# A change to a kernel

A Trainium2 kernel in raw Bass. Each change is traced through the code before it is run; then its result is given, and at the end why.

## The inputs

From the reference program:

~~~python
kernel_name = 'mk_sandwich_d1_jaxref_r4_72d827'
_drawn_inputs = setup_inputs
def setup_inputs(seed: int=0):
    np.random.seed(seed)
    _w = jnp.asarray
    def _L0_attn_setup():
        import jax, jax.numpy as jnp
        import numpy as np
        D_MODEL = 256
        NUM_HEADS = 16
        D_H = D_MODEL // NUM_HEADS
        BATCH, SEQ = (4, 512)
        key = jax.random.key(seed)
        kx, kq, kk, kv, ko = jax.random.split(key, 5)
        sigma = (2.0 / (D_MODEL + D_MODEL)) ** 0.5
        def trunc(k):
            return jax.random.truncated_normal(k, -3.0, 3.0, (D_MODEL, D_MODEL), dtype=jnp.float32) * sigma
        return {'x': jax.random.normal(kx, (BATCH, SEQ, D_MODEL), dtype=jnp.float32), 'Wq': trunc(kq), 'Wk': trunc(kk), 'Wv': trunc(kv), 'Wo': trunc(ko)}
    _L0_attn_in = _L0_attn_setup()
    def _L0_ffn_setup():
        import jax, jax.numpy as jnp
        import numpy as np
        ALPHA = 1.702
        LIMIT = 7.0
        TOP_K = 2
        key = jax.random.key(seed)
        ks = jax.random.split(key, 4)
        B, S, H, E, I = (2, 256, 256, 8, 512)
        return {'hidden_states': jax.random.normal(ks[0], (B, S, H), jnp.float32), 'router_weight': jax.random.normal(ks[1], (E, H), jnp.float32), 'router_bias': jnp.zeros((E,), jnp.float32), 'gate_up_proj': jax.random.normal(ks[2], (E, H, 2 * I), jnp.float32) * 0.02, 'gate_up_bias': jnp.zeros((E, 2 * I), jnp.float32), 'down_proj': jax.random.normal(ks[3], (E, I, H), jnp.float32) * 0.02, 'down_bias': jnp.zeros((E, H), jnp.float32)}
    _L0_ffn_in = _L0_ffn_setup()
    _d = {'L0_attn_x': _L0_attn_in['x'], 'L0_attn_Wq': _L0_attn_in['Wq'], 'L0_attn_Wk': _L0_attn_in['Wk'], 'L0_attn_Wv': _L0_attn_in['Wv'], 'L0_attn_Wo': _L0_attn_in['Wo'], 'L0_ffn_router_weight': _L0_ffn_in['router_weight'], 'L0_ffn_router_bias': _L0_ffn_in['router_bias'], 'L0_ffn_gate_up_proj': _L0_ffn_in['gate_up_proj'], 'L0_ffn_gate_up_bias': _L0_ffn_in['gate_up_bias'], 'L0_ffn_down_proj': _L0_ffn_in['down_proj'], 'L0_ffn_down_bias': _L0_ffn_in['down_bias']}
    _x0 = _d['L0_attn_x']
    _d['L0_attn_x'] = jax.random.normal(jax.random.fold_in(jax.random.key(seed), 1), (8, 1024, 256), dtype=_x0.dtype)
    del _x0
    return _d
def setup_inputs(seed=0):
    import zlib
    import numpy as np
    out = dict(_drawn_inputs(seed))
    spreads = {'L0_ffn_router_bias': (0.0, 0.486),
     'L0_ffn_gate_up_bias': (0.0, 0.1),
     'L0_ffn_down_bias': (0.0, 0.1)}
    factors = {}
    for name, (base, spread) in spreads.items():
        noise = np.random.default_rng([zlib.crc32(name.encode()), seed]).standard_normal(out[name].shape)
        drawn = base * np.exp(spread * noise) if base else spread * noise
        out[name] = jnp.asarray(drawn.astype(out[name].dtype))
    for name, factor in factors.items():
        out[name] = (out[name] * factor).astype(out[name].dtype)
    return out
~~~

## The kernel

This version passes the check below. Parts that the changes do not touch are left out, as marked.

~~~python
from contextlib import ExitStack
import concourse.bass as bass
from concourse import mybir
ALU = mybir.AluOpType
ACT = mybir.ActivationFunctionType
AX = mybir.AxisListType
F32 = mybir.dt.float32
BF16 = mybir.dt.bfloat16
I32 = mybir.dt.int32
U32 = mybir.dt.uint32
P = 128
QUAD = 32
B, S, D = 8, 1024, 256
T = B * S
H, DH = 16, 16
KT = D // P
HALF = 512
NB = HALF // P
SB = S // P
PARTS = 3
# ... lines 21 to 26 left out
MASKED = -1.0e30
ROWS = 6 * DH
ROWS_M = ROWS + 2
ROW = D + 5
REGION = T + P
TILES = T * TOPK // P + E
# ... lines 33 to 51 stand in the diff
    def on(self, instruction):
        instruction.then_inc(self.sem, 1)
        self.n += 1
    def wait(self, engine):
        engine.wait_ge(self.sem, self.start + self.n)
# ... lines 57 to 63 stand in the diff
    EXPC = [(j, q0 := max(j * P, bank * HALF), (bank + 1) * HALF - q0)
            for bank in range(2) for j in range(SB) if j * P < (bank + 1) * HALF]
    NM, NE = len(MAXC), len(EXPC)
    FIRST = sum(q0 < HALF for j, q0, w in EXPC)
    RS, RE, RP, RJ = 3, 3, 16, 4
# ... lines 69 to 72 left out
    PAIRS, PER = T // 256, 4
    WIDE = 2 * P
    HEAD_SLOTS = NM // 4
# ... lines 76 to 81 stand in the diff
    GROUPS = [range(PER * b, PER * b + PER) for b in range(B - 1)] + [range(LATE, LATE + 2), range(LATE + 2, PAIRS)]
    G_AT = [C_AT[pairs[-1]] for pairs in GROUPS]
# ... lines 84 to 87 left out
    SLOTS = range(A_AT[0] - 6, max(S_AT) + 2)
    MOMENTS = [(r, k) for slot, k, r in sorted((C_AT[r] + 3 + 6 * k, k, r) for r in range(PAIRS) for k in range(2))]
    def groups_due(steady, late, slot):
        return [n for n, start in enumerate(G_AT) if start + (steady if n in STEADY else late) == slot]
    def pairs_due(early, steady, slot):
# ... lines 93 to 98 stand in the diff
        def sb(name, shape, dt=F32):
            return ctx.enter_context(nc.sbuf_tensor(name, shape, dt))
        def sem(name):
            return ctx.enter_context(nc.semaphore(name))
        space, w_dn, b_dn, b_gu, gate_up_bias, down, down_bias = expert_weights
        w_qk = space[:, 0:1024].rearrange("p (k n) -> p k n", k=KT)
        w_v = space[:, 1024:1536].rearrange("p (k n) -> p k n", k=KT)
        ax = space[:, 1536:2560].rearrange("p (u c d) -> p u c d", u=2, c=2)
        xn = space[:, 2560:3072].rearrange("p (c d) -> p c d", c=2)
        xn_t = space[:, 3072:4096].rearrange("p (u k t) -> p u k t", u=2, k=KT)
        rest = space[:, 4096:5120].rearrange("p (m w t) -> p m w t", m=2, w=2)
        parts = space[:, 5120:8192].bitcast(BF16).rearrange("p (u z m t) -> p u z m t", u=2, z=PARTS, m=4)
        vout = space[:, 8192:10240].rearrange("p (u s c h d) -> p u s c h d", u=2, s=4, c=2, h=4)
        qs = sb("qs", [P, SETS * 4, S], BF16)
        ks = sb("ks", [P, SETS * 4, S], BF16)
# ... lines 114 to 118 left out
        pw = sb("pw", [P, RP, HALF])
        ot = sb("ot", [P, 2, HALF])
# ... lines 121 to 126 stand in the diff
        a_minus = sb("a_minus", [P, 2, 2])
        a_rstd = sb("a_rstd", [P, 2, 2])
        a_shift = sb("a_shift", [P, 2, 2])
        w_o = sb("w_o", [P, KT, D])
# ... lines 131 to 135 left out
        cx = sb("c_x", [P, 2, 2, D])
# ... lines 137 to 170 left out
        ps_s = ctx.enter_context(nc.psum_tensor("ps_s", [P, RS, HALF], F32))
        ps_e = ctx.enter_context(nc.psum_tensor("ps_e", [P, RE, HALF], F32))
        ps_o = ctx.enter_context(nc.psum_tensor("ps_o", [P, HALF], F32))
        ps_w = ctx.enter_context(nc.psum_tensor("ps_w", [P, HALF], F32))
        rows_tile = ps_s[0:2 * SB, RS - 1, 0:P // 2].bitcast(BF16)
        loads, v_loads = ([sem(f"{n}{s}") for s in range(SETS)] for n in ("loads", "v_loads"))
        rows_in, ones, carried = sem("rows_in"), sem("b_ones"), sem("b_carried")
        s_scores, s_cmax, s_rmax, s_mhi, s_mlo = (sem("s_" + n) for n in ("scores", "cmax", "rmax", "mhi", "mlo"))
        rows_ps, rows_sb = sem("rows_ps"), sem("rows_sb")
        e_scores, e_done, pv_done, cut_done = sem("e_scores"), sem("e_done"), sem("pv_done"), sem("cut_done")
        o_copied, blank_set, acc_zero = sem("o_copied"), sem("blank_set"), sem("acc_zero")
# ... lines 182 to 187 stand in the diff
        qk_out = [sem(f"qk_out{u}") for u in range(2)]
        v_out = [sem(f"v_out{u}") for u in range(2)]
        c_weights_in = sem("c_weights_in")
        o_loads = [sem(f"o_loads{u}") for u in range(2)]
        den_in, rd_out, rd_loads, cx_in = ([sem(f"{n}{u}") for u in range(2)] for n in ("den_in", "rd_out", "rd_loads", "cx_in"))
        c_den, c_on, c_w, c_raw, c_st, c_agg, c_varred, c_negated, c_rooted, c_shifted = (sem("c_" + n) for n in (
            "den", "on", "w", "raw", "st", "agg", "var", "neg", "root", "shift"))
        c_yn, c_x1, c_hn, c_tps, c_ht, c_r, c_lg, c_top, c_ix = (sem("c_" + n) for n in (
            "yn", "x1", "hn", "tps", "ht", "r", "lg", "top", "ix"))
        g_ex_in, g_ex, g_at, g_hot, g_sel, g_k, g_pos, g_base, g_total, g_rtotal, g_row, g_prod, g_slot_f, g_slots = (sem("g_" + n) for n in (
            "ex_in", "ex", "at", "hot", "sel", "k", "pos", "base", "total", "rtotal", "row", "prod", "slot_f", "slots"))
        x1_out = [sem(f"x1_out{u}") for u in range(2)]
        scattered = [sem(f"scattered{u}") for u in range(2)]
        base_set, sel_set, zero_at_ready, zeros_out, chain = (sem("g_" + n) for n in ("base_set", "sel_set", "zero_at", "zeros", "chain"))
        qk_v = qk_parts.rearrange("b w m z (f d h) t -> b w m f z d (h t)", f=2, h=4)
        x_v = x.rearrange("b (j c p) d -> (b j) p c d", c=2, p=P)
        x1_v = x1.rearrange("(n c p) d -> n p c d", c=2, p=P)
# ... lines 205 to 210 stand in the diff
            b, first = GROUPS[g][0] // PER, GROUPS[g][0] % PER * 2
            return b % 2, first, len(GROUPS[g]) * 2
        def scatters_before(b):
            return sum(2 * PER * TOPK for e in range(b % 2, b, 2))
        block = ctx.enter_context(nc.Block())
# ... lines 216 to 234 stand in the diff
            sp.dma_start(w_o[:], wo_t.rearrange("(k p) n -> p k n", p=P)).then_inc(c_weights_in, 16)
# ... lines 236 to 238 left out
            sp.dma_start(acc[0:P], blank[:, 0:D]).then_inc(acc_zero, 16)
            sp.dma_start(xs[DUMMY:DUMMY + SPARE * P].rearrange("(c p) d -> p c d", p=P),
# ... lines 241 to 265 stand in the diff
                    u, b, j = r % 2, r // PER, r % PER
                    sp.wait_ge(c_den, r + 1)
                    sp.dma_start(rden[r].rearrange("h (c t) -> (h c) t", c=P // H), den[:, u]).then_inc(rd_out[u], 16)
                for r in due(C_AT, -5, g):
# ... lines 270 to 273 left out
                    for t in range(KT):
# ... lines 275 to 280 stand in the diff
                        sp.wait_ge(qk_out[u], ((quad + 2) // 4 + 1) * PER // 2 * Q_STORES * 16)
                    sp.wait_ge(e_done, quad * NE * 4)
                    load_heads(quad + 2)
                if 0 <= quad < QUADS and c == 6:
                    sp.wait_ge(o_copied, 2 * quad + 1)
                    sp.dma_start(o_t[quad, :, 0:HALF], ot[:, 0]).then_inc(o_out[0], 16)
                if 0 < quad <= QUADS and c == 2:
                    sp.wait_ge(o_copied, 2 * quad)
                    sp.dma_start(o_t[quad - 1, :, HALF:S], ot[:, 1]).then_inc(o_out[1], 16)
                    if quad + 2 < QUADS:
                        for u in range(2):
                            sp.wait_ge(v_out[u], ((quad + 2) // 4 + 1) * PER // 2 * 16)
# ... lines 293 to 309 left out
                if g == NE * 27:
# ... lines 311 to 316 left out
                    sp.dma_start(b_gu.rearrange("p e m -> p (e m)"), gate_up_bias).then_inc(biases_in, 16)
                    sp.dma_start(b_dn.rearrange("p e d -> p (e d)"),
                                 down_bias.rearrange("(a e) d -> a (e d)", a=1).broadcast_to([P, E * D])).then_inc(biases_in, 16)
# ... lines 320 to 322 left out
            for e in range(E):
                row = sp.value_load(zero_at[0:1, e:e + 1], min_val=0, max_val=E * REGION - P)
                sp.dma_start(xs[bass.ds(row, P), :], blank[:, 0:ROW]).then_inc(zeros_out, 16)
            for u in range(2):
                sp.wait_ge(x1_out[u], PAIRS // 2 * 16)
# ... lines 328 to 330 left out
        @block.gpsimd
        def _(pool):
# ... lines 333 to 346 stand in the diff
                    pool.wait_ge(e_done, g * 4 + 4)
                    diagonal = pw[:, at:at + 4, 0:P]
                    pool.affine_select(diagonal, diagonal, [[0, 4], [1, P]], ALU.is_ge, 0.0, base=0,
# ... lines 350 to 355 left out
                if part == 2 and 1 <= head <= HEADS:
# ... lines 357 to 359 left out
                    pool.dma_start(qs[ROWS:ROWS_M, slot], mrow[:]).then_inc(rows_in, 16)
# ... lines 361 to 410 left out
        def _(dve):
            dve.memset(vout, 1.0).then_inc(v_ones, 1)
            for sel in sels.values():
                dve.memset(sel[:], 0.0).then_inc(sel_set, 1)
# ... lines 415 to 420 stand in the diff
                par = head % 2
# ... lines 422 to 428 left out
                else:
                    dve.reduce_max(dst, ps_s[:, m % RS, 0:w], AX.X).then_inc(s_cmax, 1)
# ... lines 431 to 438 left out
            def remainder(a, m):
                u, n = a % 2, 2 * a + m
                bank = ps_s[:, m] if a < EARLY else ps_w[:]
# ... lines 442 to 448 stand in the diff
                rows = slice(first, first + tiles)
                mine = h[:, half, rows]
                if q == 0:
# ... lines 452 to 456 left out
                    dve.tensor_copy(at_f[:, 0:tiles], top_at[:, half, rows, 0:TOPK]).then_inc(g_at, 1)
# ... lines 458 to 500 left out
            for g in SLOTS:
                for s in range(4):
# ... lines 503 to 514 left out
                    if s == 1:
                        for n in groups_due(22, 19, g):
                            choose(n, 1)
# ... lines 518 to 528 stand in the diff
                            if r >= 1:
                                dve.wait_ge(c_agg, MOMENTS.index((r - 1, 0)) + 1)
                            for t in range(2):
                                last = dve.bn_stats(c_stats[:, 0, t], y[:, r % 2, t])
# ... lines 533 to 617 left out
        def _(act):
            act.preload_act_table(ACT.Exp)
            act.wait_ge(v_ones, 1)
            def exponential(g, s):
                quad, c = divmod(g, NE)
# ... lines 623 to 627 left out
                act.activation(pw[:, n % RP, 0:w], ps_e[:, n % RE, 0:w], ACT.Exp, scale=SCALE).then_inc(e_done, 1)
            def high(n):
# ... lines 630 to 632 left out
                act.activation(mpart[:, 0], rmax[:, n % 2], ACT.Copy).then_inc(s_mhi, 1)
            def head_out(quad, k):
                act.wait_ge(pv_done, quad * NE + (FIRST if k == 0 else NE))
                if quad >= 1:
                    act.wait_ge(o_out[k], quad * 16)
                act.activation(ot[:, k], ps_o[:], ACT.Copy).then_inc(o_copied, 1)
            def first_part(a, m):
# ... lines 640 to 652 stand in the diff
                    if 0 <= g + 1 < NE * QUADS:
                        exponential(g + 1, s)
                    head, m = divmod((g - BEGIN) * 4 + s, NM)
                    if m == HIGH_AT and 1 <= head <= HEADS:
                        high(head - 1)
                    if s == 1:
                        if 0 <= quad < QUADS and c == FIRST + 1:
                            head_out(quad, 0)
                        if 0 < quad <= QUADS and c == 1:
                            head_out(quad - 1, 1)
# ... lines 663 to 672 stand in the diff
                            second_part(a, 0)
                        for a in due(A_AT, 4, g):
# ... lines 675 to 686 stand in the diff
                            last.then_inc(a_vout, 1)
                        for a in pairs_due(-2, -10, g):
                            u = a % 2
                            act.wait_ge(a_shifted, a + 1)
# ... lines 691 to 697 stand in the diff
                            bank = ps_w[:] if r < LATE else ps_s[:, r % 2]
                            act.wait_ge(c_w, r + 1)
                            if r >= 2:
                                act.wait_ge(c_x1, r - 1)
                            act.activation(y[:, r % 2], w_view(bank), ACT.Copy).then_inc(c_raw, 1)
# ... lines 703 to 709 left out
                        for r in due(C_AT, 11, g):
# ... lines 711 to 714 left out
                            for t in range(2):
                                last = act.activation(h[:, b % 2, r % PER * 2 + t, 0:D], x1_sb[:, u, t], ACT.Identity,
                                                      bias=c_shift[:, 1, u, t:t + 1], scale=c_rstd[:, 1, u, t:t + 1])
                            last.then_inc(c_hn, 1)
                        for r in due(C_AT, 14, g):
                            bank = ps_w[:] if r < LATE else ps_e[:, r % 2]
# ... lines 721 to 723 left out
                            act.activation(h_t[:], bank.rearrange("p (k t) -> p k t", k=KT), ACT.Copy).then_inc(c_ht, 1)
# ... lines 725 to 728 left out
                                act.wait_ge(g_row, n)
                            act.activation(ex[:, 0:tiles], diff[:, 0:tiles], ACT.Exp).then_inc(g_ex, 1)
# ... lines 731 to 736 stand in the diff
            def max_scores(m):
                head, c = divmod(m, NM)
                i, k0, w = MAXC[c]
                slot = head % (SETS * 4)
                if c == 0 and head % 4 == 0:
                    pe.wait_ge(loads[head // 4 % SETS], (head // (SETS * 4) + 1) * LOADS * 16)
# ... lines 743 to 748 left out
            def max_rows(n):
                pe.wait_ge(s_mlo, n + 1)
                pe.wait_ge(s_cmax, min((n + 1) * NM + ROWS_AT + 2 - RS, HEADS * NM))
                pe.transpose(rows_tile, mpart[:].rearrange("p z i -> p (z i)"), ident_b).then_inc(rows_ps, 1)
            def exp_scores(g, s):
                quad, c = divmod(g, NE)
# ... lines 755 to 790 left out
            def q_or_k(a, m, steps):
                u, n = a % 2, 2 * a + m
                bank = ps_s[:, m] if a < EARLY else ps_w
                if steps[0] == 0:
                    if m == 0:
                        pe.wait_ge(a_xt, a + 1)
                    if n == 0:
                        pe.wait_ge(qkv_w_in, 48)
                    if a >= EARLY:
                        bank_free()
                        used.append((a_r1, n + 1))
                    elif a >= 1:
# ... lines 803 to 822 stand in the diff
            def project(r, t):
                u = r % 2
                if t == 1:
                    bank = ps_w if r < LATE else ps_s[:, u]
                elif r < LATE:
                    bank = ps_w
                    bank_free()
                    used.append((c_raw, r + 1))
                else:
                    bank = ps_s[:, u]
# ... lines 833 to 873 left out
            def rank(n):
# ... lines 875 to 880 left out
                for f in range(tiles):
                    last = pe.matmul(ps_w[:, (f + 1) * E:(tiles + 1) * E].rearrange("p (c e) -> p c e", e=E), consts["ones_b"],
                                     sel[:, f:f + 1].broadcast_to([P, tiles - f, E]), start=False, stop=(f == tiles - 1))
                last.then_inc(g_k, 1)
# ... lines 885 to 893 stand in the diff
                        max_scores(m)
# ... lines 895 to 903 left out
                    if s == 1:
                        for a in due(A_AT, 0, g):
                            turn_over(a)
                        for a in due(A_AT, 1, g):
                            q_or_k(a, 0, (0, 1))
                        for a in due(A_AT, 2, g):
# ... lines 910 to 919 stand in the diff
                            project(r, 1)
# ... lines 921 to 931 left out
def expert_stage(nc, xs, acc, gate_up, w_dn, biases, loaded, consts, table, expert_f, load_x1):
    b_gu, b_dn = biases
    weights_in, biases_in = loaded
    with ExitStack() as ctx:
        def sb(name, shape, dt=F32):
            return ctx.enter_context(nc.sbuf_tensor(name, shape, dt))
        def sem(name):
            return ctx.enter_context(nc.semaphore(name))
# ... lines 940 to 966 left out
        block = ctx.enter_context(nc.Block())
        @block.sync
        def _(sp):
            def slots(j):
                return sp.value_load(table[0:1, 0, bass.ds(j, 1)], min_val=0, max_val=DUMMY + (SPARE - 1) * P)
            def load(j, u):
                sp.dma_start(xin[:, u], xs[bass.ds(slots(j), P), :]).then_inc(x_in[u], 16)
            def load_weights(n, u):
                e = sp.value_load(table[0:1, 1, bass.ds(n, 1)], min_val=0, max_val=E - 1)
                sp.dma_start(w_gu[:, u:u + 1], gate_up[bass.ds(e, 1)].rearrange("e (k p) n -> p e k n", p=P)).then_inc(w_in[u], 16)
            for u in range(2):
                load(u, u)
                load_weights(u, u)
            sp.wait_ge(xt_ps, 1)
            load(2, 0)
            with sp.Fori(0, TILES // 2) as i:
                j = i * 2
                for u in range(2):
                    sp.wait_ge(xt_ps, j + u + 2)
                    load(j + u + 3, 1 - u)
                    sp.wait_ge(gu_ps, 2 * (j + u) + 2)
                    load_weights(j + u + 2, u)
            for u in range(2):
                sp.wait_ge(x_in[u], (TILES // 2 + 2 - u) * 16)
                sp.wait_ge(w_in[u], (TILES // 2 + 1) * 16)
# ... lines 992 to 1000 left out
                dve.tensor_tensor(place[:, bass.ds(n, 1)], xin[:, u, D + 4:D + 5], consts["row"], ALU.max).then_inc(taken, 1)
# ... lines 1002 to 1036 left out
        def _(act):
            act.preload_act_table(ACT.Sigmoid)
            def rows(n, u):
                act.wait_ge(xt_ps, n + 1)
                act.activation(x_t[:, u], ps_x[:], ACT.Copy).then_inc(xt_ready, 1)
            def sigmoid(n, u):
                act.wait_ge(gate_ready, n + 1)
                act.activation(sig[:, u], gate[:, u], ACT.Sigmoid, scale=ALPHA).then_inc(sig_ready, 1)
            act.sem_inc(y_ready, 2)
            rows(0, 0)
            rows(1, 1)
            sigmoid(0, 0)
            for pairs in (range(0, T // P), range(T // P, TILES // 2)):
                with act.Fori(pairs.start, pairs.stop) as i:
                    if pairs.start == 0:
                        load_x1(act, i)
                    for u in range(2):
                        n = i * 2 + u
                        rows(n + 2, u)
                        sigmoid(n + 1, 1 - u)
                        act.wait_ge(y_biased, n + 1)
                        act.wait_ge(taken, 2 * (n + 1))
                        act.wait_ge(y_free, n + 1)
                        act.activation(y[:, u], biased[:, u], ACT.Copy, scale=weight[:, bass.ds(n, 1)]).then_inc(y_ready, 1)
        @block.gpsimd
        def _(pool):
            def prepare(n, u):
                pool.wait_ge(y_ready, n + 3)
                pool.tensor_tensor(place_now[:, u:u + 1], place[:, bass.ds(n, 1)], consts["zero"].bitcast(I32), ALU.add).then_inc(place_ready, 1)
                pool.wait_ge(place_ready, n + 1)
                pool.wait_ge(carried, n + 1)
                pool.tensor_tensor(pad[:], consts["zero"], consts["zero"], ALU.add).then_inc(carried, 1)
            def add(u):
                pool.indirect_dma_start(out=acc, out_offset=bass.IndirectOffsetOnAxis(place_now[:, u:u + 1], 0),
                                        in_=y[:, u], in_offset=None, compute_op=ALU.add).then_inc(y_out, 16)
            pool.sem_inc(y_free, 2)
            pool.sem_inc(carried, 1)
            prepare(0, 0)
            add(0)
            prepare(1, 1)
            pool.wait_ge(y_out, 16)
            pool.sem_inc(y_free, 1)
            add(1)
            with pool.Fori(1, TILES // 2) as i:
                for u in range(2):
                    n = i * 2 + u
                    prepare(n, u)
                    pool.wait_ge(y_out, n * 16)
                    pool.sem_inc(y_free, 1)
                    add(u)
            pool.wait_ge(y_out, TILES * 16)
        @block.tensor
        def _(pe):
            def expert_of(n):
                return pe.value_load(table[0:1, 1, bass.ds(n, 1)], min_val=0, max_val=E - 1)
            def gate_or_up(n, i, u, half, first=False):
                if not first:
                    pe.wait_ge(up_ready, n - 1)
                pe.wait_ge(xt_ready, n + 1)
                pe.wait_ge(w_in[u], i * 16 + 16)
                for m in range(half * KI, half * KI + KI):
                    for k in range(KT):
                        last = pe.matmul(ps_g[:, u, half, m % KI], w_gu[:, u, k, m * P:(m + 1) * P], x_t[:, u, k],
                                         start=(k == 0), stop=(k == KT - 1))
                last.then_inc(gu_ps, 1)
            def turn_rows(u):
                for k in range(KT):
                    last = pe.transpose(ps_x[:, k], xin[:, u, k * P:(k + 1) * P], consts["ident"])
                last.then_inc(xt_ps, 1)
            pe.wait_ge(x_in[0], 16)
            pe.wait_ge(taken, 2)
            turn_rows(0)
            gate_or_up(0, 0, 0, 0, first=True)
            gate_or_up(0, 0, 0, 1, first=True)
            pe.wait_ge(x_in[1], 16)
            pe.wait_ge(taken, 4)
            turn_rows(1)
            def turn(n, i, u, first=False):
                gate_or_up(n + 1, i + u, 1 - u, 0, first)
                pe.wait_ge(x_in[u], i * 16 + 32)
                pe.wait_ge(taken, 2 * (n + 3))
                turn_rows(u)
                gate_or_up(n + 1, i + u, 1 - u, 1, first)
                e = expert_of(n)
                pe.wait_ge(act_ready, n + 1)
                for m in range(KI):
                    last = pe.matmul(ps_y[:, u, 0:D], act_h[:, u, m], w_dn[:, bass.ds(e, 1), m], start=(m == 0), stop=(m == KI - 1))
                last.then_inc(y_ps, 1)
            pe.wait_ge(weights_in, E * 16)
            for u in range(2):
                turn(u, 0, u, first=(u == 0))
            with pe.Fori(1, TILES // 2) as i:
                for u in range(2):
                    turn(i * 2 + u, i, u)
# ... lines 1131 to 1134 left out
        def sb(name, shape, dt=F32):
            return ctx.enter_context(nc.sbuf_tensor(name, shape, dt))
        def sem(name):
            return ctx.enter_context(nc.semaphore(name))
# ... lines 1139 to 1152 left out
        block = ctx.enter_context(nc.Block())
        @block.sync
        def _(sp):
            def load(n):
                sp.dma_start(moe[:, n % RA], acc_v[n]).then_inc(moe_in[n % RA], 16)
            for n in range(RA):
                load(n)
            for n in range(STEPS):
                if n + RA < STEPS:
                    sp.wait_ge(normed_ready, n + 1)
                    load(n + RA)
                sp.wait_ge(added, n + 1)
                sp.dma_start(out_v[n], res[:, n % RO]).then_inc(out_done[n % RO], 16)
            for u in range(RO):
                sp.wait_ge(out_done[u], len(range(u, STEPS, RO)) * 16)
        @block.gpsimd
        def _(pool):
            pool.wait_ge(x1_in, T // P * 16)
            for n in range(STEPS):
                pool.wait_ge(normed_ready, n + 1)
                if n >= RO:
                    pool.wait_ge(out_done[n % RO], n // RO * 16)
                pool.tensor_tensor(res[:, n % RO], normed[:, n % 2], x1[:, n * NB:(n + 1) * NB], ALU.add).then_inc(added, 1)
        @block.scalar
        def _(act):
            act.preload_act_table(ACT.Sqrt)
            for n in range(STEPS):
                act.wait_ge(mv_ready, n + 1)
                act.activation(std[:, n % 2], mv[:, n % 2, :, 1], ACT.Sqrt, bias=EPS).then_inc(std_ready, 1)
        @block.vector
        def _(dve):
            def moments(n):
                dve.wait_ge(moe_in[n % RA], (n // RA + 1) * 16)
                for c in range(NB):
                    last = dve.bn_stats(stats[:, n % 2, c], moe[:, n % RA, c])
                last.then_inc(stats_ready, 1)
                dve.wait_ge(stats_ready, n + 1)
                dve.memset(pad[:], 0.0)
                for c in range(NB):
                    last = dve.bn_aggr(mv[:, n % 2, c], stats[:, n % 2, c])
                last.then_inc(mv_ready, 1)
            def normalise(n):
                dve.wait_ge(std_ready, n + 1)
                dve.reciprocal(rstd[:, n % 2], std[:, n % 2]).then_inc(rstd_ready, 1)
                dve.wait_ge(rstd_ready, n + 1)
                if n >= 2:
                    dve.wait_ge(added, n - 1)
                for c in range(NB):
                    last = dve.tensor_scalar(normed[:, n % 2, c], moe[:, n % RA, c], mv[:, n % 2, c, 0:1],
                                             rstd[:, n % 2, c:c + 1], ALU.subtract, ALU.mult)
                last.then_inc(normed_ready, 1)
            moments(0)
            for n in range(1, STEPS):
                moments(n)
                normalise(n - 1)
            normalise(STEPS - 1)
def ffn_attention_kernel(nc, x, wq_t, wk_t, wv_t, wo_t, router_t, router_bias, gate_up, gate_up_bias, down, down_bias,
                         const32, const16, out):
    def scratch(name, shape, dt=F32):
        return nc.dram_tensor(name, shape, dt, kind="Internal").ap()
    qk_parts = scratch("qk_parts", [B, 2, 2, PARTS, P, S], BF16)
    v_aug = scratch("v_aug", [B, 4, P, SB, 4, 2 * DH])
# ... lines 1215 to 1219 left out
    with ExitStack() as ctx:
        def sb(name, shape, dt=F32):
            return ctx.enter_context(nc.sbuf_tensor(name, shape, dt))
        c32 = sb("c32", list(const32.shape))
        c16 = sb("c16", list(const16.shape), BF16)
        expert_f = sb("expert_f", [P, ENTRIES])
        base = sb("base", [P, E])
        table = sb("table", [P, 2, ENTRIES], I32)
        space = sb("space", [P, E * KI * D + E * D + E * 2 * KI])
        w_dn = space[:, 0:E * KI * D].rearrange("p (e k n) -> p e k n", e=E, k=KI)
        b_dn = space[:, E * KI * D:E * KI * D + E * D].rearrange("p (e d) -> p e d", e=E)
# ... lines 1231 to 1237 stand in the diff
            at += width
# ... lines 1239 to 1245 stand in the diff
        def load_x1(engine, n):
            engine.dma_start(x1_sb[:, bass.ds(n, 1)], x1_v[:, bass.ds(n, 1)]).then_inc(x1_in, 16)
        expert_stage(nc, xs, acc, gate_up, w_dn, (b_gu, b_dn), (weights_in, biases_in), consts, table, expert_f, load_x1)
# ... lines 1249 to 1251 left out
def constants():
# ... lines 1253 to 1261 left out
    const32 = np.concatenate([np.broadcast_to(wide[n].astype(np.float32).reshape(-1 if wide[n].ndim == 1 else P, w)
                                              if wide[n].ndim > 1 else wide[n].astype(np.float32)[None, :], (P, w))
                              for n, w in COLUMNS], axis=1)
    after = index[None, :] > index[:, None]
    const16 = np.concatenate([np.eye(P), np.ones((P, P)), after, np.zeros((P, HALF - P)), np.where(after, MASKED, 0)], axis=1)
# ... lines 1267 to 1274 left out
    const32, const16 = constants()
# ... lines 1276 to 1292 left out
~~~

## The check

Each version is built for the chip and then run in the instruction-level simulator with its race detector on. The run must end, and the outputs must be finite and agree with the reference within bounds. A version can fail by a data race, a semaphore race, a deadlock, NaN or inf, wrong values, a read of memory that it has not written, or a refusal by the build. The simulator fills memory that was never written with NaN and refuses most reads of bytes that still belong to an earlier tile. The race detector takes semaphore waits and drains, with what follows from them, as order. Queue order serves between TensorE's matmuls and transposes, except in the row-tile case below; on another engine it does not order a compute instruction's write after an earlier compute instruction's read, whatever the distance. It also counts as data races, when nothing orders them, two engines on one PSUM bank and 32-partition quadrant, reads included; two matmuls from different row tiles of one tiling mode into one bank and quadrant; and two Pool instructions in which different Q7 cores both read or both write the same 16 partitions, the cores being counted from each operand's start partition. A wait on an engine's compute instruction covers its earlier compute instructions. Most reads of SBUF or PSUM bytes last written under another tensor's name are refused, padding included.

## Change 1, to the kernel above

~~~diff
--- before.py
+++ after.py
@@ -33,19 +33,6 @@
 DUMMY = E * REGION
 SPARE = 12
 ENTRIES = TILES + 4
-def opening_stage(nc, const32, const16, c32, c16, consts_in):
-    with ExitStack() as ctx:
-        c16_in = ctx.enter_context(nc.sbuf_tensor("c16_in", list(const16.shape), F32))
-        block = ctx.enter_context(nc.Block())
-        @block.sync
-        def _(sp):
-            sp.dma_start(c32[:], const32).then_inc(consts_in, 16)
-            sp.dma_start(c16_in[:], const16).then_inc(consts_in, 16)
-        @block.vector
-        def _(dve):
-            dve.wait_ge(consts_in, 32)
-            dve.tensor_copy(c16[:], c16_in[:]).then_inc(consts_in, 1)
-            dve.wait_ge(consts_in, 33)
 class Marks:
     def __init__(self, sem, start):
         self.sem, self.start, self.n = sem, start, 0
@@ -57,7 +44,7 @@
 def due(starts, offset, slot):
     return [n for n, start in enumerate(starts) if start + offset == slot]
 def attention_layer(nc, x, wq_t, wk_t, wv_t, wo_t, router_t, router_bias, qk_parts, v_aug, o_t, rden, x1, xs, acc, consts, ident_b, after,
-                    kept, expert_weights, w_dn_in, biases_in):
+                    constants_in, kept, expert_weights, w_dn_in, biases_in):
     HEADS, QUADS = B * H, B * H // 4
     SETS, AHEAD = 3, 6
     MAXC = [(i, k0, min(HALF, (i + 1) * P - k0)) for i in range(SB) for k0 in range(0, (i + 1) * P, HALF)]
@@ -76,6 +63,7 @@
     BEGIN = -AHEAD * HEAD_SLOTS
     EARLY = 4
     A_AT = [BEGIN - 18 + 3 * a for a in range(EARLY)] + [BEGIN - 5, BEGIN + 2] + [NE * (a - 6) - 4 for a in range(6, PAIRS)]
+    V_AT = [BEGIN - 4 + a for a in range(EARLY)] + [start + 6 for start in A_AT[EARLY:]]
     FIRST_EVEN = 6
     LATE = PAIRS - PER
     C_AT = [NE * (r + 4) + 3 for r in range(LATE)] + [NE * QUADS + d for d in (4, 7, 12, 15)]
@@ -93,6 +81,7 @@
         return [n for n, start in enumerate(A_AT) if start + (early if n < FIRST_EVEN else steady) == slot]
     LOADS = 12
     Q_STORES = 4
+    const32, const16, c32, c16, consts_in = constants_in
     base, table, expert_f = kept
     iota_e = consts["iota_e"]
     with ExitStack() as ctx:
@@ -121,6 +110,7 @@
         pad = sb("b_pad", [P, 4])
         summed = sb("summed", [P, RJ, HALF], BF16)
         blank = sb("blank", [P, 1024])
+        c16_in = pw[:, 8:10].rearrange("p a b -> p (a b)")[:, 0:const16.shape[1]]
         a_stats = sb("a_stats", [P, 2, 6])
         a_mv = sb("a_mv", [P, 2, 2, 2])
         a_var = sb("a_var", [P, 2, 2])
@@ -182,6 +172,7 @@
         o_out = [sem(f"o_out{k}") for k in range(2)]
         qkv_w_in, v_ones = sem("qkv_w_in"), sem("v_ones")
         ax_in = [sem(f"ax_in{u}") for u in range(2)]
+        ax_early = sem("ax_early")
         a_st, a_agg, a_varred, a_negated, a_rooted, a_shifted = (sem("a_" + n) for n in ("st", "agg", "var", "neg", "root", "shift"))
         a_xn, a_tps, a_xt, a_qk, a_p1, a_r1, a_p2, a_p3, a_v, a_vout = (sem("a_" + n) for n in (
             "xn", "tps", "xt", "qk", "p1", "r1", "p2", "p3", "v", "vout"))
@@ -205,6 +196,20 @@
         acc_v = acc[P:].rearrange("(p g n) d -> p g (n d)", p=P, g=16)
         o_v = o_t.rearrange("(b t q) (s z d) (j c) -> b j t z q s d c", b=B, t=KT, s=4, z=2, c=WIDE)[:, :, :, 0]
         den_v = o_t.rearrange("(b q) (s r) (j c n) -> b j r q s c n", b=B, s=4, j=PER, n=H * WIDE // P)[:, :, DH]
+        def x_of(a):
+            return cx[:, a - 2] if 2 <= a < EARLY else ax[:, a % 2]
+        def x_there(engine, a):
+            if 2 <= a < EARLY:
+                engine.wait_ge(ax_early, 2 * 16)
+            else:
+                engine.wait_ge(ax_in[a % 2], (1 if a < 2 else a // 2) * 16)
+        def xn_t_of(a):
+            return pw[:, 12 + a].rearrange("p (k t) -> p k t", k=KT) if a < EARLY else xn_t[:, a % 2]
+        def parts_of(a):
+            if 2 <= a < EARLY:
+                three = pw[:, 3 * (a - 2):3 * (a - 1)].rearrange("p a b -> p (a b)")
+                return three.bitcast(BF16).rearrange("p (z m t) -> p z m t", z=PARTS, m=4)
+            return parts[:, a % 2]
         def w_view(bank):
             return bank.rearrange("p (c d) -> p c d", c=2)
         def ring_of(g):
@@ -216,19 +221,26 @@
         @block.sync
         def _(sp):
             def load_heads(quad):
-                b, s, u, row = quad // 4, quad % 4, quad % SETS, 0
+                b, s, u, nth = quad // 4, quad % 4, quad % SETS, 0
                 for z, often in ((0, 3), (1, 2), (2, 1)):
                     for k in range(often):
-                        rows = slice(row, row + DH)
+                        rows = slice(nth, ROWS, ROWS // DH)
                         sp.dma_start(qs[rows, u * 4:u * 4 + 4].rearrange("r h t -> r (h t)"),
                                      qk_v[b, 0, s // 2, s % 2, z]).then_inc(loads[u], 16)
                         sp.dma_start(ks[rows, u * 4:u * 4 + 4].rearrange("r h t -> r (h t)"),
                                      qk_v[b, 1, s // 2, s % 2, k]).then_inc(loads[u], 16)
-                        row += DH
+                        nth += 1
             def load_values(quad):
                 sp.dma_start(vs[:, quad % SETS], v_aug[quad // 4, quad % 4]).then_inc(v_loads[quad % SETS], 16)
-            for u in range(2):
-                sp.dma_start(ax[:, u], x_v[u]).then_inc(ax_in[u], 16)
+            def store_values(a):
+                u, b, j = a % 2, a // PER, a % PER
+                sp.wait_ge(a_vout, a + 1)
+                sp.dma_start(v_aug[b, :, :, 2 * j:2 * j + 2].rearrange("s p c h d -> p s (c h d)"),
+                             vout[:, u].rearrange("p s c h d -> p s (c h d)")).then_inc(v_out[u], 16)
+            sp.dma_start(c32[:], const32).then_inc(consts_in, 16)
+            sp.dma_start(c16_in, const16).then_inc(consts_in, 16)
+            for a in range(EARLY):
+                sp.dma_start(x_of(a), x_v[a]).then_inc(ax_in[a] if a < 2 else ax_early, 16)
             for j, w in enumerate((wq_t, wk_t)):
                 sp.dma_start(w_qk[:, :, j * D:(j + 1) * D], w.rearrange("(k p) n -> p k n", p=P)).then_inc(qkv_w_in, 16)
             sp.dma_start(w_v, wv_t.rearrange("(k p) n -> p k n", p=P)).then_inc(qkv_w_in, 16)
@@ -241,25 +253,28 @@
                          blank[:, 0:ROW].unsqueeze(1).broadcast_to([P, SPARE, ROW])).then_inc(acc_zero, 16)
             for g in SLOTS:
                 quad, c = divmod(g, NE)
-                for a in due(A_AT, 9, g):
+                for a in pairs_due(7, 9, g):
                     u, b, j = a % 2, a // PER, a % PER
                     sp.wait_ge(a_p3, 2 * a + 2)
                     for m in range(4):
                         sp.dma_start(qk_parts[b, m // 2, m % 2, :, :, j * WIDE:(j + 1) * WIDE].rearrange("z p t -> p z t"),
-                                     parts[:, u, :, m]).then_inc(qk_out[u], 16)
-                    sp.wait_ge(a_vout, a + 1)
-                    sp.dma_start(v_aug[b, :, :, 2 * j:2 * j + 2].rearrange("s p c h d -> p s (c h d)"),
-                                 vout[:, u].rearrange("p s c h d -> p s (c h d)")).then_inc(v_out[u], 16)
+                                     parts_of(a)[:, :, m]).then_inc(qk_out[u], 16)
+                    if a >= EARLY:
+                        store_values(a)
                 for a in pairs_due(-1, -9, g):
-                    if a + 2 < PAIRS:
-                        sp.wait_ge(a_xn, a + 1)
+                    if EARLY <= a + 2 < PAIRS:
+                        sp.wait_ge(a_xn, a - 1 if a < EARLY else a + 1)
                         sp.dma_start(ax[:, a % 2], x_v[a + 2]).then_inc(ax_in[a % 2], 16)
                 if g == BEGIN:
                     for u in range(2):
                         sp.wait_ge(qk_out[u], EARLY // 2 * Q_STORES * 16)
+                    load_heads(0)
+                    for a in range(EARLY):
+                        store_values(a)
+                    for early in range(1, SETS):
+                        load_heads(early)
+                    for u in range(2):
                         sp.wait_ge(v_out[u], EARLY // 2 * 16)
-                    for early in range(SETS):
-                        load_heads(early)
                     for early in range(SETS):
                         load_values(early)
                 for r in due(C_AT, -6, g):
@@ -275,6 +290,8 @@
                         sp.dma_start(rd_in[:, u, t], rden[r, t * 8:(t + 1) * 8].unsqueeze(1).broadcast_to([8, DH, WIDE])).then_inc(rd_loads[u], 16)
                     if r >= 2:
                         sp.wait_ge(c_x1, r - 1)
+                    else:
+                        sp.wait_ge(a_xn, EARLY)
                     sp.dma_start(cx[:, u], x_v[r]).then_inc(cx_in[u], 16)
                 if 0 < quad and quad + 2 < QUADS and c == 0:
                     for u in range(2):
@@ -333,14 +350,17 @@
             pool.memset(blank[:], 0.0).then_inc(blank_set, 1)
             pool.memset(pad[:, 0:1], 0.0).then_inc(carried, 1)
             pool.wait_ge(carried, 1)
-            pool.memset(ks[ROWS:ROWS_M], -1.0).then_inc(ones, 1)
-            pool.wait_ge(ones, 1)
+            pool.wait_ge(consts_in, 2 * 16)
             def third(a, m):
                 u, n = a % 2, 2 * a + m
                 pool.wait_ge(a_p2, n + 1)
-                pool.tensor_tensor(parts[:, u, 2, 2 * m:2 * m + 2], rest[:, m], parts[:, u, 1, 2 * m:2 * m + 2],
+                pool.tensor_tensor(parts_of(a)[:, 2, 2 * m:2 * m + 2], rest[:, m], parts_of(a)[:, 1, 2 * m:2 * m + 2],
                                    ALU.subtract).then_inc(a_p3, 1)
             for g in SLOTS:
+                if g == BEGIN:
+                    pool.wait_ge(a_p3, 2 * EARLY + 1)
+                    pool.memset(ks[ROWS:ROWS_M], -1.0).then_inc(ones, 1)
+                    pool.wait_ge(ones, 1)
                 if 0 <= g < NE * QUADS and g % NE in DIAGONAL:
                     quad, c = divmod(g, NE)
                     at = c * 4 % RP
@@ -415,6 +435,9 @@
             for e in range(E):
                 last = dve.memset(base[:, e:e + 1], float(e * REGION))
             last.then_inc(base_set, 1)
+            dve.wait_ge(consts_in, 2 * 16)
+            dve.tensor_copy(c16[:], c16_in).then_inc(consts_in, 1)
+            dve.wait_ge(consts_in, 2 * 16 + 1)
             def maximum(m):
                 head, c = divmod(m, NM)
                 i, k0, w = MAXC[c]
@@ -442,7 +465,7 @@
                 dve.wait_ge(a_p1, n + 1)
                 if n >= 2:
                     dve.wait_ge(a_p3, n - 1)
-                dve.tensor_tensor(rest[:, m], bank.rearrange("p (w t) -> p w t", w=2), parts[:, u, 0, 2 * m:2 * m + 2],
+                dve.tensor_tensor(rest[:, m], bank.rearrange("p (w t) -> p w t", w=2), parts_of(a)[:, 0, 2 * m:2 * m + 2],
                                   ALU.subtract).then_inc(a_r1, 1)
             def choose(n, q):
                 half, first, tiles = ring_of(n)
@@ -518,11 +541,11 @@
                         for n in groups_due(27, 21, g):
                             place(n, 0)
                         for a in pairs_due(-6, -16, g):
-                            dve.wait_ge(ax_in[a % 2], (a // 2 + 1) * 16)
+                            x_there(dve, a)
                             if a >= 1:
                                 dve.wait_ge(a_agg, a)
                             for t in range(2):
-                                last = dve.bn_stats(a_stats[:, t], ax[:, a % 2, t])
+                                last = dve.bn_stats(a_stats[:, t], x_of(a)[:, t])
                             last.then_inc(a_st, 1)
                         for r in due(C_AT, 3, g):
                             dve.wait_ge(c_raw, r + 1)
@@ -640,13 +663,13 @@
                 u, n = a % 2, 2 * a + m
                 bank = ps_s[:, m] if a < EARLY else ps_w[:]
                 act.wait_ge(a_qk, n + 1)
-                if m == 0 and a >= 2:
+                if m == 0 and a >= EARLY:
                     act.wait_ge(qk_out[u], a // 2 * Q_STORES * 16)
-                act.activation(parts[:, u, 0, 2 * m:2 * m + 2], bank.rearrange("p (w t) -> p w t", w=2), ACT.Copy).then_inc(a_p1, 1)
+                act.activation(parts_of(a)[:, 0, 2 * m:2 * m + 2], bank.rearrange("p (w t) -> p w t", w=2), ACT.Copy).then_inc(a_p1, 1)
             def second_part(a, m):
                 u, n = a % 2, 2 * a + m
                 act.wait_ge(a_r1, n + 1)
-                act.activation(parts[:, u, 1, 2 * m:2 * m + 2], rest[:, m], ACT.Copy).then_inc(a_p2, 1)
+                act.activation(parts_of(a)[:, 1, 2 * m:2 * m + 2], rest[:, m], ACT.Copy).then_inc(a_p2, 1)
             for g in SLOTS:
                 quad, c = divmod(g, NE)
                 for s in range(4):
@@ -663,10 +686,10 @@
                     if s == 2:
                         for a in due(A_AT, 0, g):
                             act.wait_ge(a_tps, a + 1)
-                            if a >= 2:
+                            if a >= EARLY + 2:
                                 act.wait_ge(a_v, a - 1)
                             bank = ps_e[:, 0] if a < EARLY else ps_w[:]
-                            act.activation(xn_t[:, a % 2], bank.rearrange("p (k t) -> p k t", k=KT), ACT.Copy).then_inc(a_xt, 1)
+                            act.activation(xn_t_of(a), bank.rearrange("p (k t) -> p k t", k=KT), ACT.Copy).then_inc(a_xt, 1)
                         for a in due(A_AT, 2, g):
                             first_part(a, 0)
                         for a in due(A_AT, 3, g):
@@ -675,12 +698,12 @@
                             first_part(a, 1)
                         for a in due(A_AT, 5, g):
                             second_part(a, 1)
-                        for a in due(A_AT, 6, g):
+                        for a in due(V_AT, 1, g):
                             u = a % 2
                             act.wait_ge(a_v, a + 1)
                             if a >= 2:
                                 act.wait_ge(v_out[u], a // 2 * 16)
-                            bank = ps_s[:, 2] if a < EARLY else ps_w[:]
+                            bank = ps_e[:, 1 + a % 2] if a < EARLY else ps_w[:]
                             for t in range(2):
                                 last = act.activation(vout[:, u, :, t, :, 0:DH],
                                                       bank[:, t * D:(t + 1) * D].rearrange("p (s h d) -> p s h d", s=4, h=4), ACT.Copy)
@@ -691,7 +714,7 @@
                             if a >= 1:
                                 act.wait_ge(a_tps, a)
                             for t in range(2):
-                                last = act.activation(xn[:, t], ax[:, u, t], ACT.Identity, bias=a_shift[:, u, t:t + 1],
+                                last = act.activation(xn[:, t], x_of(a)[:, t], ACT.Identity, bias=a_shift[:, u, t:t + 1],
                                                       scale=a_rstd[:, u, t:t + 1])
                             last.then_inc(a_xn, 1)
                         for r in due(C_AT, 1, g):
@@ -731,6 +754,7 @@
         @block.tensor
         def _(pe):
             used = []
+            pe.wait_ge(consts_in, 2 * 16 + 1)
             def bank_free():
                 if used:
                     pe.wait_ge(*used[-1])
@@ -803,20 +827,20 @@
                         pe.wait_ge(a_r1, n - 1)
                 for step in steps:
                     w, k = divmod(step, KT)
-                    last = pe.matmul(bank[:, w * WIDE:(w + 1) * WIDE], w_qk[:, k, (2 * m + w) * P:(2 * m + w + 1) * P], xn_t[:, u, k],
+                    last = pe.matmul(bank[:, w * WIDE:(w + 1) * WIDE], w_qk[:, k, (2 * m + w) * P:(2 * m + w + 1) * P], xn_t_of(a)[:, k],
                                      start=(k == 0), stop=(k == KT - 1))
                 if steps[-1] == 3:
                     last.then_inc(a_qk, 1)
             def values(a, t):
-                bank = ps_s[:, 2] if a < EARLY else ps_w
+                bank = ps_e[:, 1 + a % 2] if a < EARLY else ps_w
                 if t == 0:
                     if a >= EARLY:
                         bank_free()
                         used.append((a_vout, a + 1))
-                    elif a >= 1:
-                        pe.wait_ge(a_vout, a)
+                    elif a >= 2:
+                        pe.wait_ge(a_vout, a - 1)
                 for k in range(KT):
-                    last = pe.matmul(bank[:, t * D:(t + 1) * D], xn_t[:, a % 2, k, t * P:(t + 1) * P], w_v[:, k],
+                    last = pe.matmul(bank[:, t * D:(t + 1) * D], xn_t_of(a)[:, k, t * P:(t + 1) * P], w_v[:, k],
                                      start=(k == 0), stop=(k == KT - 1))
                 if t == 1:
                     last.then_inc(a_v, 1)
@@ -885,9 +909,9 @@
             for g in SLOTS:
                 if g == BEGIN:
                     pe.wait_ge(a_r1, 2 * EARLY)
-                    pe.wait_ge(a_vout, EARLY)
                 if g == -1:
                     pe.wait_ge(ones, 1)
+                    pe.wait_ge(a_vout, EARLY)
                 for s in range(4):
                     m = (g - BEGIN) * 4 + s
                     if 0 <= m < HEADS * NM:
@@ -910,10 +934,10 @@
                             q_or_k(a, 0, (2, 3))
                         for a in due(A_AT, 4, g):
                             q_or_k(a, 1, (2, 3))
-                        for a in due(A_AT, 5, g):
+                        for a in due(V_AT, 0, g):
+                            values(a, 1)
+                        for a in due(V_AT, -1, g):
                             values(a, 0)
-                        for a in due(A_AT, 6, g):
-                            values(a, 1)
                         for r in due(C_AT, 0, g):
                             project(r, 0)
                         for r in due(C_AT, 1, g):
@@ -1231,7 +1255,6 @@
         b_gu = space[:, E * KI * D + E * D:].rearrange("p (e m) -> p e m", e=E)
         consts_in, weights_in, biases_in, x1_in = (ctx.enter_context(nc.semaphore(n)) for n in (
             "consts_in", "expert_weights_in", "expert_biases_in", "x1_in"))
-        opening_stage(nc, const32, const16, c32, c16, consts_in)
         consts, at = {}, 0
         for name, width in COLUMNS:
             consts[name] = c32[:, at:at + width]
@@ -1239,7 +1262,7 @@
         for n, name in enumerate(("ident_b", "ones_b", "before_b")):
             consts[name] = c16[:, n * P:(n + 1) * P]
         attention_layer(nc, x, wq_t, wk_t, wv_t, wo_t, router_t, router_bias, qk_parts, v_aug, o_t, rden, x1, xs, acc, consts,
-                        consts["ident_b"], c16[:, 3 * P:3 * P + HALF], (base[:], table, expert_f),
+                        consts["ident_b"], c16[:, 3 * P:3 * P + HALF], (const32, const16, c32, c16, consts_in), (base[:], table, expert_f),
                         (space, w_dn, b_dn, b_gu, gate_up_bias, down, down_bias), weights_in, biases_in)
         x1_sb = sb("x1_all", [P, T // P, D])
         x1_v = x1.rearrange("(p n) d -> p n d", p=P)
~~~

### Trace

1. The diff, hunk by hunk.
 - `opening_stage` goes. Its two constant DMAs move to SP inside `attention_layer`, its `tensor_copy` moves to DVE, and PE and Pool gain waits on `consts_in`.
 - `V_AT` is new: it gives slots for the value projection.
 - `c16_in` becomes a view of `pw[:, 8:10]`.
 - `ax_early`, `x_of`, `x_there`, `xn_t_of`, `parts_of` are new. For a < 4 they place x in `cx`, turned rows in `pw[:, 12+a]`, and parts of a = 2, 3 in `pw[:, 0:6]`.
 - `load_heads` uses rows of stride 6.
 - `store_values` is split out of the early stores, and the parts stores move from offset 9 to `pairs_due(7, 9, g)`.
 - At `BEGIN`, SP interleaves loads and value stores.
 - Pool's `memset(ks[ROWS:ROWS_M], -1.0)` moves to `g == BEGIN`.
 - Early values move from `ps_s[:, 2]` to `ps_e[:, 1 + a % 2]`.
 - ACT's vout copy moves from `due(A_AT, 6, g)` to `due(V_AT, 1, g)`. PE's values move to `V_AT` -1 and 0.
 - PE's wait on `a_vout, EARLY` moves from `BEGIN` to -1.

2. The numbers. MAXC has one chunk for i = 0..3 and two for i = 4..7, so NM = 12 and HEAD_SLOTS = 3. `BEGIN` = -18. EXPC has 4 + 8 entries, so NE = 12. `A_AT` = -36, -33, -30, -27, -23, -16, then -4, 8, 20 and so on. `V_AT` = -22, -21, -20, -19, then -17, -10, 2 and so on. SLOTS starts at -42.

3. Constants. The const16 width is 128+128+128+384+128 = 896, and the `pw` view holds 1024, so the slice fits. SP raises `consts_in` to 32, DVE copies and raises it to 33, and PE waits for `2 * 16 + 1`. The increments of 32 and 1 are ordered, since DVE adds only after its own wait for 32. This closes.

4. Do the `pw` views collide with the exponentials? Parts for a = 2 take slots 0..2 (1536 fp32 = 3072 bf16 = 3·4·256), a = 3 takes 3..5, c16 takes 8..9, xn_t takes 12..15. They are disjoint. The first exponential writes slot 0 at g = -1. It depends on heads, and SP issues `load_heads(0)` only after `sp.wait_ge(qk_out[u], EARLY // 2 * Q_STORES * 16)`, so the parts stores have been read out. Slots 12..15 are read by values; ACT's vout waits `a_v` before any of its later writes. All of it is one tensor name, so no foreign-name read arises.

5. `cx` as early x: loads raise `ax_early` to 32, and both are awaited together. The later `cx` load for r < 2 now waits `a_xn, EARLY`, after ACT's last read. DVE's `bn_stats` reads come before `a_xn` through the statistics chain. Sound.

6. `load_heads`: `slice(nth, 96, 6)` gives 16 rows for nth = 0..5, covering all 96. Query and key parts use the same permutation, so a contraction over all 96 rows keeps its value. The row range in `max_scores` is left out and is not guessed at. The partition step sits in dim 0.

7. Pool's memset waits for `a_p3` ≥ 9, which is third(4, 0), issued by Pool itself. The slots of `third` are left out. ACT's second_part(4, 0) stands at -23 + 3 or so, ahead of -18, so the count can be reached if third(4, 0) precedes slot -18. The printed lines do not decide it.

8. Early values: PE issues values(0,0) at -23, values(0,1) at -22, values(1,1) then values(2,0) at -21. The latter waits `a_vout` ≥ 1, and ACT's vout(0) is at slot -21, s = 2. Ahead of that copy ACT has first_part(4, 0), whose last matmuls PE issues at -21 before the `V_AT` loops. This moves on. vout(2) at -19 waits `v_out[0]` ≥ 16; SP stores that at -18, and its earlier waits need only ACT work up to -22. This also moves on.

9. Now the pairs from EARLY up. For a = 4, values(4, 0) runs at slot -18 and executes `used.append((a_vout, a + 1))`, that is (a_vout, 5). values(4, 1) runs at slot -17, s = 1. Before the change ACT copied it at A_AT + 6 = -17, s = 2. With `due(V_AT, 1, g)` and V_AT[4] = -17, the copy falls in slot -16, s = 2. Does anything on PE or ACT need `ps_w` before that?

10. A_AT[5] = BEGIN + 2 = -16. At slot -16, s = 1, PE runs `for a in due(A_AT, 0, g): turn_over(a)` with a = 5. ACT reads its result from `ps_w[:]` (`bank = ps_e[:, 0] if a < EARLY else ps_w[:]`), so turn_over(5) writes the bank still holding values(4). The body is left out, but the ring for `ps_w` is `bank_free`, whose `used[-1]` is (a_vout, 5). Any other `ps_w` user in between would meet the same wait sooner.

11. ACT at slot -16, s = 2 issues in this order: `for a in due(A_AT, 0, g): act.wait_ge(a_tps, a + 1)`, meaning `a_tps` ≥ 6, and only further down the same branch the `due(V_AT, 1, g)` copy, which raises `a_vout` to 5. ACT waits for turn_over(5); PE's turn_over(5) waits for vout(4), which stands behind that wait on ACT. The ACT queue is strict FIFO by the Trainium skill's TensorE page, so the copy cannot overtake. The cycle is closed, with no other increment of `a_vout` or `a_tps` in sight.

12. Could turn_over lack the wait? Then it would overwrite `ps_w` before ACT's read of values(4), which stands behind ACT's wait for turn_over(5), so wrong values instead; the passing code's guard is `bank_free` everywhere it is printed for `ps_w`, so the cycle is the likelier form.

13. A second spot of the same kind: a = 10 has vout at 44 + 7 = 51, and C_AT[0] = 51. There `project(0, 0)` at s = 1 calls `bank_free` on (a_vout, 11), while ACT at slot 51 does `exponential(52, 2)` ahead of the copy. The call of `exp_scores` is left out, but `pe.wait_ge(ones, 1)` at -1 suggests g + 1 per slot, so PE would issue those scores only at s = 2, behind the blocked project. It would stop there too, though later.

14. Weighing. The constants, the `pw` views, the `cx` reuse and the early values hold on the printed lines. The one-slot delay of vout for a ≥ 4 makes ACT wait on `a_tps` 6 ahead of the copy that PE needs before turn_over(5). This is met at slot -16 on every schedule, before any output. The forecast is a deadlock between ACT and PE; wrong values through `ps_w` are the lesser alternative if the hidden turn_over has no guard.

Verdict before the run: it deadlocks (chance of passing: 5 in 100).

### Result

The version deadlocked.

~~~text
DeadlockException: Deadlock detected!
simulate(): machine quiescent with 8 timeline(s) still parked — deadlock:
  Core 0: ACT waits for PE, PE waits for ACT.
  The program has branches, so an instruction said to be still to come may never run.
  Core 0: ACT is stuck at I-10745 (Activation, kernel.py:692): a_tps (Sem141) is 5 and must be >= 6. PE I-15850 (Matmult, kernel.py:813) would add 1, but comes 4 instructions after I-15846, where PE is stuck; 26 more instructions would add to it.
  Core 0: PE is stuck at I-15846 (EventSemaphore, just before kernel.py:813): a_vout (Sem149) is 4 and must be >= 5. ACT I-10749 (Activation, kernel.py:708) would add 1, but comes 3 instructions after I-10745, where ACT is stuck; 27 more instructions would add to it.
  Core 0: PL is stuck at I-1781 (TensorTensor, kernel.py:375): s_mhi (Sem116) is 0 and must be >= 1. ACT I-10751 (Activation, kernel.py:656) would add 1, but comes 4 instructions after I-10745, where ACT is stuck; 127 more instructions would add to it.
  Core 0: DVE is stuck at I-4475 (TensorReduce, kernel.py:453): s_scores (Sem113) is 10 and must be >= 11. PE I-15852 (Matmult, kernel.py:771) would add 1, but comes 5 instructions after I-15846, where PE is stuck; 1525 more instructions would add to it.
  Core 0: SP is stuck at I-152 (DMACopy, kernel.py:238): a_vout (Sem149) is 4 and must be >= 5. ACT I-10749 (Activation, kernel.py:708) would add 1, but comes 3 instructions after I-10745, where ACT is stuck; 27 more instructions would add to it.
~~~

## Trying a fix

Steps 9 to 11 found this: ACT's a_tps ≥ 6 is turn_over(5), PE's a_vout ≥ 5 is values(4)'s copy, queued behind that wait at slot -16. The copy must return to slot V_AT, s = 2; moving V_AT itself would advance PE's values. This also cures step 13's spot.

~~~diff
--- before.py
+++ after.py
@@ -699,5 +699,5 @@
                         for a in due(A_AT, 5, g):
                             second_part(a, 1)
-                        for a in due(V_AT, 1, g):
+                        for a in due(V_AT, 0, g):
                             u = a % 2
                             act.wait_ge(a_v, a + 1)
~~~

PE issues values(a, 1) at V_AT, s = 1, so the copy at s = 2 has its input and precedes the next turn_over. Late pairs regain offset 6. Early copies move to slots -22 to -19; copies 2 and 3 wait for v_out, but SP's earlier waits need only ACT work up to slot -22. The remaining risk is a race or wrong value in left-out lines that the deadlock hid, such as the row order in max_scores. Chance of passing: 77 in 100.

The patched version passed the check.

The run confirms that the cycle is gone and that no second fault lay behind it in the check; the patched version was not run on a chip. The patch cures the fault, step 13's spot included. It gives up the extra slot between the early pairs' value matmuls and their copies, which no fault required; early value slots and banks stay as the change made them. The forecast's `max_scores` worry guessed at left-out lines and did not materialise.

## Why change 1 failed

The rule comes from the code and the message: an in-order engine cannot reach an increment that stands behind its own wait. Before the change the loop `due(A_AT, 6, g)` protected these lines: for pair 4 it freed `ps_w` at slot -17, one slot before ACT had to wait for pair 5's rows.

A chip would hang too: the Trainium skill's TensorE page makes ScalarE strict FIFO and completes matmuls in program order, and the wait values are fixed.

The trace in hindsight. The forecast was right, and by the true cause. Steps 9 to 11 decided it, and their slots and counts recount correctly.

Step 1 is false where it says "For a < 4 they place x in `cx`": `x_of` uses `cx` only for `2 <= a < EARLY`, so a = 0 and 1 stay in `ax`.

Steps 10 and 12 leaned on the left-out body of `turn_over`; PE's stop on `a_vout` settles that the guard exists. Step 7's doubt also closes: Pool is stuck later, at `s_mhi`.

Step 13's second spot, slot 51, rests on the left-out call of `exp_scores` and was not reached in the failing version. The patched version lacks it: its copy for a = 10 stands at slot 50.

To carry over. When a copy that frees a shared PSUM bank is moved to a later slot, find the next user of that bank on the producing engine, and check that the copying engine does not wait for that user, or for anything that the producing engine issues behind it, before it issues the copy.
